# A change to a kernel

A Trainium2 kernel in raw Bass. Each change is traced through the code before it is run; then its result is given, and at the end why.

## The inputs

From the reference program:

~~~python
kernel_name = 'mk_adj_ffn_d1_adj_r2_6966b3'
~~~

The reference program's inputs, by name, type and shape:

~~~text
x: float32 [32, 256, 256]
adj: float32 [32, 256, 256]
L0_gnn_W1: float32 [256, 256]
L0_gnn_b1: float32 [256]
L0_gnn_W2: float32 [256, 256]
L0_gnn_b2: float32 [256]
L0_gnn_W3: float32 [256, 256]
L0_gnn_b3: float32 [256]
L0_ffn_W_hash: float32 [4, 256]
L0_ffn_W1: float32 [64, 256, 1024]
L0_ffn_b1: float32 [64, 1024]
L0_ffn_W2: float32 [64, 1024, 256]
L0_ffn_b2: float32 [64, 256]
~~~

## The kernel

This version passes the check below. Parts that the changes do not touch are left out, as marked.

~~~python
import concourse.bass as bass
from concourse import mybir
from contextlib import ExitStack
def gnn_then_hash_routed_experts(
    nc: bass.Bass,
    x: bass.AP,
    adj: bass.AP,
    gw1: bass.AP,
    gb1: bass.AP,
    gw2: bass.AP,
    gb2: bass.AP,
    gw3: bass.AP,
# ... lines 13 to 19 left out
):
# ... lines 21 to 23 left out
    i32 = mybir.dt.int32
    ALU = mybir.AluOpType
    ACT = mybir.ActivationFunctionType
    AX = mybir.AxisListType
    P = 128
    B, N, D = x.shape
    E, _, F = ew1.shape
    K = 2
    T = B * N
    CAP = -(-(T * K * 5) // (E * 4))
    EPS = 1e-5
    BUCKET_SCALE = 8.0
    PAIRS = B // 2
    TPP = 2 * N // P
    KD = D // P
    NT = T // P
    JF = F // P
    WIDTHS = [128, 192, 256, CAP]
    PLAIN = 192
    HIDDEN_RING = 4
# ... lines 44 to 65 stand in the diff
            return ctx.enter_context(nc.sbuf_tensor(name, shape, dt))
        def sem(name):
            return ctx.enter_context(nc.semaphore(name))
        ident = sb("ident", [P, P])
# ... lines 70 to 76 stand in the diff
            ones_f = sb1("ones_f", [P, P])
# ... lines 78 to 84 stand in the diff
            gw3_sb = sb1("gw3_sb", [P, KD, D])
            gb1_sb = sb1("gb1_sb", [P, KD])
            gb2_sb = sb1("gb2_sb", [P, KD])
# ... lines 88 to 98 stand in the diff
            s2 = sb1("s2", [P, 2, KD, D])
# ... lines 100 to 108 stand in the diff
            floor_i = sb1("floor_i", [P, 3, K * TPP], i32)
            floor_f = sb1("floor_f", [P, 3, K * TPP])
            bucket = sb1("bucket", [P, K * TPP])
            same = sb1("same", [P, TPP])
            onehot = sb1("onehot", [P, K, TPP, E], bf16)
# ... lines 114 to 123 stand in the diff
        w1_lo = sb("w1_lo", [P, KD, F], fp32r)
        h_hi = sb("h_hi", [P, JF, CAP], fp32r)
        h_lo = sb("h_lo", [P, JF, CAP], fp32r)
        hid = sb("hid", [P, HIDDEN_RING, CAP])
# ... lines 128 to 140 stand in the diff
        COUNTS = ps[:, 7, 0:E]
        XT_BANKS, H_BANK, H_BANKS, Y_BANK2 = ps[:, 0:2, :], 2, 4, 6
        def bank(b, g):
            return ps[:, 4 * g + b, :].rearrange("p (k n) -> p k n", k=2)
        def y_bank(c, m):
            return ps[0:m, Y_BANK2 + c // 2, (c % 2) * D:(c % 2) * D + D]
        S = {n: sem(n) for n in """
# ... lines 148 to 156 stand in the diff
        w1_loaded = [sem(f"w1_loaded{s}") for s in range(2)]
# ... lines 158 to 164 stand in the diff
            return 2 * j + u // 2 + HALF * (u % 2)
        def later(j, u, d):
            return j + (u + d) // U, (u + d) % U
        def uses(j, u):
            return 2 * j + u // 2 + 1
        def rounds_sent(eng, j, u, d):
            at, place = later(j, u, d)
            eng.wait_ge(y_sent[place], SENT * (at + 1))
# ... lines 173 to 197 left out
        def passed(eng):
            eng.sem_inc(S["passed"], 1)
        def is_first(i):
            return isinstance(i, int) and i == 0
        def is_last(i, n):
            return isinstance(i, int) and i == n - 1
        @block.sync
        def _(sp):
            def load_x(i):
                sp.dma_start(x_in[:, :, :], x_tok[bass.ds(i * 2 * N, 2 * N), :].rearrange(
                    "(t p) d -> p t d", p=P)).then_inc(S["x_loaded"], 16)
# ... lines 209 to 217 stand in the diff
            def load_w2(j, u, h):
                sp.dma_start(w2_half[:, h, :, :], ew2[expert(j, u), h * F // 2:(h + 1) * F // 2, :].rearrange(
                    "(f p) d -> p f d", p=P)).then_inc(w2_loaded[h], 16)
            def load_b2(j, u):
                sp.dma_start(eb2_bc[:, u % 2, :], eb2[expert(j, u), :].partition_broadcast(
# ... lines 223 to 226 left out
            with nc.allow_non_contiguous_dma(reason="256 bias values, once"):
                sp.dma_start(gb1_sb[:, :], gb1.rearrange("(k p) -> p k", p=P)).then_inc(S["consts_in"], 16)
                sp.dma_start(gb2_sb[:, :], gb2.rearrange("(k p) -> p k", p=P)).then_inc(S["consts_in"], 16)
            sp.dma_start(gw2_sb[:, :, :], gw2.rearrange("(k p) d -> p k d", p=P)).then_inc(S["consts_in"], 16)
            sp.dma_start(gw3_sb[:, :, :], gw3.rearrange("(k p) d -> p k d", p=P)).then_inc(S["consts_in"], 16)
            sp.dma_start(gb3_bc[:, :], gb3.partition_broadcast(P)).then_inc(S["consts_in"], 16)
            for k in range(K):
# ... lines 234 to 246 stand in the diff
                load_b2(0, u)
            def fill(j, u, n):
                sp.dma_start(rows_hbm[bass.ds(expert(j, u) * STRIDE + n, FILL), :],
                             empty_row[:, :]).then_inc(filled[u], 16)
            def load_rows(j, u, n):
# ... lines 252 to 254 left out
                def body(w):
# ... lines 256 to 259 left out
                    if rest:
                        sp.dma_start(xr[0:rest, u, full, :], rows_hbm[bass.ds(
                            row + full * P, rest), :]).then_inc(xr_loaded[u], 16 if full else 32)
                by_width(sp, n, body)
            sp.wait_ge(S["count_made"], 1)
            passed(sp)
# ... lines 266 to 271 stand in the diff
            def round_of_loads(j):
                n = first_counts if is_first(j) else counts_of(sp, mybir.EngineType.SP, j, 2)
                for u in range(U):
                    i = U * j + u
                    if not (is_last(j, E // U) and u >= 2):
                        fill(*later(j, u, 2), n[u + 2])
                    if not (is_first(j) and u < 2):
                        sp.wait_ge(S["hid_ps"], JF * (i - 1))
# ... lines 280 to 288 left out
                            load_w2(j, u, h)
                    if not (is_first(j) and u < 2):
                        sp.wait_ge(S["y_made"], i - 1)
                        load_b2(j, u)
# ... lines 293 to 305 stand in the diff
            nc.gpsimd.memset(ones_f[:, :], 1.0)
# ... lines 307 to 334 stand in the diff
                                        ALU.add).then_inc(S["pool_step"], 1)
                pool.wait_ge(S["pool_step"], 2 * i + 2)
                nc.gpsimd.tensor_tensor(run_cnt[:, :], run_cnt[:, :], two_cnt[:, 0, :], ALU.add).then_inc(S["pool_step"], 1)
                pool.wait_ge(S["pool_step"], 2 * i + 3)
# ... lines 339 to 344 stand in the diff
                    for t in range(TPP):
                        c = k * TPP + t
                        nc.gpsimd.indirect_dma_start(
# ... lines 348 to 384 stand in the diff
                with pool.If(n > PLAIN):
                    for q in range(4):
                        pool.wait_ge(S["w1_hi"], 2 * i + q // 2 + 1)
                        cols = slice(q * F // 4, (q + 1) * F // 4)
                        nc.gpsimd.tensor_tensor(w1_lo[:, :, cols], w1_sb[:, u % 2, :, cols],
                                                w1_hi[:, :, cols].bitcast(fp32), ALU.subtract).then_inc(S["w1_lo"], 1)
                with pool.Else():
                    pool.wait_ge(S["w1_hi"], 2 * i + 2)
                    passed(pool)
                    for q in range(4):
                        pool.drain().then_inc(S["w1_lo"], 1)
                pool.wait_ge(S["w2_hi"], 2 * i + 2)
                nc.gpsimd.tensor_tensor(w2_low[:, u % 2, JF // 2:, :], w2_half[:, 1, :, :],
                                        w2_hi[:, u % 2, JF // 2:, :].bitcast(fp32), ALU.subtract).then_inc(w2_lo[1], 1)
# ... lines 399 to 408 left out
        def _(act):
            act.wait_ge(S["consts_in"], 16 * N_CONSTS)
            def out_of_psum(to, frm, ready, done, g_no):
                act.wait_ge(ready, g_no + 1)
                nc.scalar.copy(to, frm).then_inc(done, 1)
            def relu_out(to, g, b, bias, ready, done, g_no):
                act.wait_ge(ready, g_no + 1)
                for hb in range(KD):
                    last = nc.scalar.activation(to[:, g, hb, :], bank(b, g)[:, hb, :], ACT.Relu,
                                                bias=bias[:, hb:hb + 1])
# ... lines 419 to 424 stand in the diff
                        act.wait_ge(S["o3_ps"], 2 * (i - 1) + g + 1)
                    out_of_psum(adj_t[:, g, :, :], bank(T_BANK, g), S["adj_t_ps"], S["adj_t_sb"], 2 * i + g)
                for g in range(2):
                    out_of_psum(y_t[:, g, :, :], bank(Y_BANK, g), S["y_ps"], S["y_sb"], 2 * i + g)
                for g in range(2):
                    relu_out(h1_t, g, H1_BANK, gb1_sb, S["h1_ps"], S["h1_sb"], 2 * i + g)
                for g in range(2):
# ... lines 432 to 440 stand in the diff
            def w2_hi_parts(j, u):
                i = U * j + u
                if not (is_first(j) and u < 2):
                    act.wait_ge(S["down_done"], i - 1)
                for h in range(2):
                    act.wait_ge(w2_loaded[h], 16 * (i + 1))
                    nc.scalar.copy(w2_hi[:, u % 2, h * JF // 2:(h + 1) * JF // 2, :],
                                   w2_half[:, h, :, :]).then_inc(S["w2_hi"], 1)
            w2_hi_parts(0, 0)
            def round_of_gelus(j):
                n = counts_of(act, mybir.EngineType.Activation, j, 0)
                for u in range(U):
                    i = U * j + u
                    bias = bass.ds(expert(j, u), 1)
                    def body(w):
                        for f in range(JF):
                            if f == 0 and w > PLAIN and not (is_first(j) and u == 0):
                                act.wait_ge(S["down_done"], i)
                            act.wait_ge(S["hid_ps"], JF * i + f + 1)
                            if not (is_first(j) and u == 0 and f < HIDDEN_RING):
                                act.wait_ge(S["hid_lo"], JF // 2 * i + (f - HIDDEN_RING) // 2 + 1)
                            h_ps = ps[:, H_BANK + f % H_BANKS, 0:w]
                            last = nc.scalar.activation(hid[:, f % HIDDEN_RING, 0:w], h_ps, ACT.Gelu,
                                                        bias=eb1_t[:, f, bias])
                            if w > PLAIN:
                                last = nc.scalar.activation(h_hi[:, f, 0:w], h_ps, ACT.Gelu, bias=eb1_t[:, f, bias])
                            last.then_inc(S["gelu_done"], 1)
                    by_width(act, n[u], body)
# ... lines 469 to 532 stand in the diff
                        last = nc.vector.tensor_tensor_reduce(
                            out=prod[:, c, :], in0=payload[:, 0, t, 0:D], in1=hash_bc[:, k, :], scale=1.0,
                            scalar=0.0, op0=ALU.mult, op1=ALU.add, accum_out=score[:, c:c + 1])
                step(last)
                step(nc.vector.tensor_scalar(floor_i[:, 0, :], score[:, :], BUCKET_SCALE, None, ALU.mult))
                step(nc.vector.tensor_copy(floor_f[:, 0, :], floor_i[:, 0, :]))
# ... lines 539 to 549 left out
                if not is_first(i):
                    dve.wait_ge(S["run_made"], i)
                nc.vector.tensor_tensor(tile_cnt[:, :, :], onehot[:, 0, :, :], onehot[:, 1, :, :],
                                        ALU.add).then_inc(S["cnt_made"], 1)
            def slots(i):
                dve.wait_ge(S["prefix_ps"], i + 1)
# ... lines 556 to 582 stand in the diff
                    assert made["n"] - at == PER_PAIR, (made["n"] - at, PER_PAIR)
                    made["base"], made["n"] = 0, made["n"] + (PAIRS - 3) * PER_PAIR
            pairs(dve, pair_of_graphs)
            slots(PAIRS - 1)
            dve.wait_ge(S["total_ps"], 1)
            nc.vector.tensor_scalar(count[:, :].rearrange("p (a h) -> p h a", h=2),
                                    COUNTS.rearrange("p (h a) -> p h a", h=2), float(CAP), None,
                                    ALU.min).then_inc(S["count_made"], 1)
            dve.wait_ge(S["count_made"], 1)
            passed(dve)
            def hidden_parts(j, u, n):
                i = U * j + u
                def body(w):
                    for g in range(JF // 2):
                        fs = slice(2 * g, 2 * g + 2)
                        ring = hid[:, 2 * g % HIDDEN_RING:2 * g % HIDDEN_RING + 2, 0:w]
                        if g == 0 and w <= PLAIN and not (is_first(j) and u == 0):
                            dve.wait_ge(S["down_done"], i)
                        dve.wait_ge(S["gelu_done"], JF * i + 2 * g + 2)
                        if w <= PLAIN:
                            nc.vector.tensor_copy(h_hi[:, fs, 0:w], ring).then_inc(S["hid_hi"], 1)
                        else:
                            dve.sem_inc(S["hid_hi"], 1)
                        dve.wait_ge(S["hid_hi"], JF // 2 * i + g + 1)
                        nc.vector.tensor_tensor(h_lo[:, fs, 0:w], ring, h_hi[:, fs, 0:w].bitcast(fp32),
                                                ALU.subtract).then_inc(S["hid_lo"], 1)
                by_width(dve, n, body)
            def next_operands(j, u, n):
                i = U * j + u
                def body(w):
                    if w > PLAIN:
                        dve.wait_ge(w1_loaded[u % 2], 16 * uses(j, u))
                        for h in range(2):
                            cols = slice(h * F // 2, (h + 1) * F // 2)
                            nc.vector.tensor_copy(w1_hi[:, :, cols], w1_sb[:, u % 2, :, cols]).then_inc(S["w1_hi"], 1)
                    else:
                        for h in range(2):
                            dve.drain().then_inc(S["w1_hi"], 1)
                    if not (is_first(j) and u < 2):
                        dve.wait_ge(S["hid_ps"], JF * (i - 1))
                    dve.wait_ge(S["xt_ps"], i + 1)
                    if w > PLAIN:
                        nc.vector.tensor_copy(xt_hi[:, u % 2, :, 0:w], XT_BANKS[:, :, 0:w]).then_inc(S["xt_hi"], 1)
                        dve.wait_ge(S["xt_hi"], i + 1)
                        nc.vector.tensor_tensor(xt_lo[:, u % 2, :, 0:w], XT_BANKS[:, :, 0:w],
                                                xt_hi[:, u % 2, :, 0:w].bitcast(fp32),
                                                ALU.subtract).then_inc(S["xt_sb"], 1)
                    else:
                        for k, done in enumerate((S["xt_hi"], S["xt_sb"])):
                            nc.vector.tensor_copy(xt[:, u % 2, k, 0:w], XT_BANKS[:, k, 0:w]).then_inc(done, 1)
                by_width(dve, n, body)
            def w2_lo_half(j, u):
                dve.wait_ge(S["w2_hi"], 2 * (U * j + u) + 1)
                nc.vector.tensor_tensor(w2_low[:, u % 2, 0:JF // 2, :], w2_half[:, 0, :, :],
# ... lines 637 to 657 stand in the diff
            def round_of_results(j):
                n = first_counts if is_first(j) else counts_of(dve, mybir.EngineType.DVE, j, 1)
                for u in range(U):
                    hidden_parts(j, u, n[u])
                    if not (is_last(j, E // U) and u == 3):
                        next_operands(*later(j, u, 1), n[u + 1])
# ... lines 664 to 680 stand in the diff
            pe.wait_ge(S["consts_in"], 16 * N_CONSTS)
            pe.wait_ge(S["eb1_loaded"], 16)
            def product(to, lhs, rhs, done):
                for b in range(KD):
                    for k in range(KD):
                        last = nc.tensor.matmul(to[:, b, :], lhs(k, b), rhs(k), start=(k == 0), stop=(k == KD - 1))
                last.then_inc(done, 1)
            def half(b):
                return slice(b * P, b * P + P)
            for f in range(JF):
                last = nc.tensor.transpose(ps[:, 3, f * E:f * E + E], eb1_in[:, f * P:f * P + P], ident[0:E, 0:E])
            last.then_inc(S["b1_ps"], 1)
            def prefix(i):
                pe.wait_ge(S["cnt_made"], i + 1)
                if not is_first(i):
                    pe.wait_ge(S["run_made"], i)
# ... lines 697 to 702 left out
                nc.tensor.matmul(PREFIX, ones_b[:, :], run_cnt[:, :].unsqueeze(1).to_broadcast([P, TPP, E]),
                                 start=False, stop=True).then_inc(S["prefix_ps"], 1)
            def pair_of_graphs(i):
                for g in range(2):
                    if g == 0:
                        pe.wait_ge(S["adj_loaded"], 16 * (i + 1))
                    for mb in range(KD):
                        for nb in range(KD):
                            last = nc.tensor.transpose(bank(T_BANK, g)[:, mb, half(nb)],
                                                       adj_in[:, 2 * g + nb, half(mb)], ident[:, :])
                    last.then_inc(S["adj_t_ps"], 1)
                for g in range(2):
                    pe.wait_ge(S["xn_made"], i + 1)
# ... lines 716 to 718 left out
                for g in range(2):
                    pe.wait_ge(S["y_sb"], 2 * i + g + 1)
                    if not is_first(i):
                        pe.wait_ge(S["x1_made"], 2 * (i - 1) + g + 1)
                    product(bank(H1_BANK, g), lambda k, b: gw1_sb[:, k, half(b)],
                            lambda k: y_t[:, g, k, :], S["h1_ps"])
                for g in range(2):
                    pe.wait_ge(S["h1_sb"], 2 * i + g + 1)
                    if is_first(i):
                        pe.wait_ge(S["b1_sb"], 1)
                    elif g == 0:
                        pe.wait_ge(S["prefix_read"], i)
# ... lines 731 to 748 left out
            pe.wait_ge(S["run_made"], PAIRS)
            nc.tensor.matmul(COUNTS, ones_b[:, :], run_cnt[:, :], start=True, stop=True).then_inc(S["total_ps"], 1)
            pe.wait_ge(S["count_made"], 1)
            passed(pe)
            def rows_in(j, u):
                pe.wait_ge(xr_loaded[u], 32 * (j + 1))
                if not (is_first(j) and u == 0):
                    pe.wait_ge(S["xt_sb"], U * j + u)
                for c, m in blocks(CAP):
                    for k in range(KD):
                        last = nc.tensor.transpose(XT_BANKS[:, k, c * P:c * P + m], xr[0:m, u, c, half(k)],
                                                   ident[0:m, 0:m])
                last.then_inc(S["xt_ps"], 1)
            def up(j, u, w):
                i = U * j + u
                pe.wait_ge(w1_loaded[u % 2], 16 * uses(j, u))
                pe.wait_ge(S["xt_sb"], i + 1)
                for f in range(JF):
                    if w > PLAIN:
                        pe.wait_ge(S["w1_lo"], 4 * i + f // 2 + 1)
                    if not (is_first(j) and u == 0 and f < H_BANKS):
                        pe.wait_ge(S["gelu_done"], JF * i + f + 1 - H_BANKS)
# ... lines 771 to 776 left out
                    for at, (lhs, rhs) in enumerate(parts):
                        last = nc.tensor.matmul(to, lhs, rhs, start=(at == 0), stop=(at == len(parts) - 1))
                    last.then_inc(S["hid_ps"], 1)
            def down(j, u, w):
                i = U * j + u
                if not (is_first(j) and u == 0):
                    pe.wait_ge(S["y_made"], i)
                for c, m in blocks(w):
                    for f in range(JF):
                        if c == 0 and f % (JF // 2) == 0:
                            pe.wait_ge(w2_lo[f // (JF // 2)], i + 1)
                        if c == 0 and f % 2 == 0:
                            pe.wait_ge(S["hid_lo"], JF // 2 * i + f // 2 + 1)
                        for at, (hp, wp) in enumerate(((h_hi, w2_hi), (h_hi, w2_low), (h_lo, w2_hi))):
                            last = nc.tensor.matmul(y_bank(c, m), hp[:, f, c * P:c * P + m],
                                                    wp[:, u % 2, f, :], start=(f == 0 and at == 0),
                                                    stop=(f == JF - 1 and at == 2))
                last.then_inc(S["down_done"], 1)
            rows_in(0, 0)
            def round_of_products(j):
                n = counts_of(pe, mybir.EngineType.PE, j, 0)
                for u in range(U):
                    def body(w):
                        up(j, u, w)
                        if not (is_last(j, E // U) and u == 3):
                            rows_in(*later(j, u, 1))
                        down(j, u, w)
                    by_width(pe, n[u], body)
# ... lines 805 to 811 stand in the diff
    from concourse import mybir as _mybir
    from concourse.bass_utils import run_bass_kernel_spmd as _run
    nc = _bacc.Bacc("TRN2", target_bir_lowering=False, num_devices=1)
    arrays, args = {}, []
    for name in _INS:
        a = _np.ascontiguousarray(inputs[name])
        arrays[f"in_{name}_dram"] = a
        args.append(nc.dram_tensor(f"in_{name}_dram", a.shape, _mybir.dt.from_np(a.dtype), kind="ExternalInput").ap())
    for i, (shape, dtype) in enumerate(_OUTS):
        dt = _mybir.dt.from_np(_np.dtype(dtype))
        args.append(nc.dram_tensor(f"out_{i}_dram", shape, dt, kind="ExternalOutput").ap())
# ... lines 823 to 826 stand in the diff
~~~

## The check

Each version is built for the chip and then run in the instruction-level simulator with its race detector on. The run must end, and the outputs must be finite and agree with the reference within bounds. A version can fail by a data race, a semaphore race, a deadlock, NaN or inf, wrong values, a read of memory that it has not written, or a refusal by the build. The simulator fills memory that was never written with NaN and refuses most reads of bytes that still belong to an earlier tile. The race detector takes semaphore waits and drains, with what follows from them, as order. Queue order serves between TensorE's matmuls and transposes, except in the row-tile case below; on another engine it does not order a compute instruction's write after an earlier compute instruction's read, whatever the distance. It also counts as data races, when nothing orders them, two engines on one PSUM bank and 32-partition quadrant, reads included; two matmuls from different row tiles of one tiling mode into one bank and quadrant; and two Pool instructions in which different Q7 cores both read or both write the same 16 partitions, the cores being counted from each operand's start partition. A wait on an engine's compute instruction covers its earlier compute instructions. Most reads of SBUF or PSUM bytes last written under another tensor's name are refused, padding included.

## Change 1, to the kernel above

~~~diff
--- before.py
+++ after.py
@@ -44,22 +44,18 @@
     FILL = P
     STRIDE = CAP + FILL
     CB = -(-CAP // P)
+    SPARE = CB * P
     ROW = D + 4
-    NONE = float(1 << 20)
+    ID, WEIGHT = D, D + 1
+    DROPPED = float(1 << 20)
     U = 4
     HALF = E // 2
-    LOADED = 16
-    SENT = 48
-    G = KD * F // (K * D)
-    LAST = NT // G
-    ZROWS = 8
+    SENT = 16 * CB
     def blocks(w):
         return [(c, min(P, w - c * P)) for c in range(-(-w // P))]
     rows_hbm = nc.dram_tensor("expert_rows", (E * STRIDE, ROW), fp32, kind="Internal").ap()
-    pairs_hbm = nc.dram_tensor("pair_results", (T * K, D), fp32, kind="Internal").ap()
     x_tok = x.rearrange("b n d -> (b n) d")
     adj_tok = adj.rearrange("b n m -> (b n) m")
-    out_tok = out.rearrange("b n d -> (b n) d")
     ctx = ExitStack()
     with ctx:
         def sb(name, shape, dt=fp32):
@@ -70,7 +66,7 @@
         eb1_t = sb("eb1_t", [P, JF, E])
         empty_row = sb("empty_row", [FILL, ROW])
         count = sb("count", [P, E], i32)
-        x1 = sb("x1", [P, NT, D])
+        spare_no = sb("spare_no", [P, CB])
         with ExitStack() as first:
             def sb1(name, shape, dt=fp32):
                 return first.enter_context(nc.sbuf_tensor(name, shape, dt))
@@ -78,7 +74,7 @@
             ones_b = sb1("ones_b", [P, P], bf16)
             before = sb1("before", [P, P], bf16)
             expert_no = sb1("expert_no", [P, E])
-            pair_id = sb1("pair_id", [P, PAIRS, K, TPP], i32)
+            token_no = sb1("token_no", [P, PAIRS, TPP])
             minus_half = sb1("minus_half", [P, TPP])
             gw1_sb = sb1("gw1_sb", [P, KD, D])
             gw2_sb = sb1("gw2_sb", [P, KD, D])
@@ -88,11 +84,11 @@
             gb3_bc = sb1("gb3_bc", [P, D])
             hash_bc = sb1("hash_bc", [P, K, D])
             eb1_in = sb1("eb1_in", [E, F])
-            zeros_t = sb1("zeros", [P, ZROWS * D])
             x_in = sb1("x_in", [P, TPP, D])
             adj_in = sb1("adj_in", [P, TPP, N])
             xn = sb1("xn", [P, TPP, D])
-            xb3_t = sb1("xb3", [P, TPP, D])
+            xb3 = sb1("xb3", [P, TPP, D])
+            x1 = sb1("x1", [P, TPP, D])
             adj_t = sb1("adj_t", [P, 2, KD, N])
             y_t = sb1("y_t", [P, 2, KD, N])
             h1_t = sb1("h1_t", [P, 2, KD, N])
@@ -100,9 +96,10 @@
             h2_t = sb1("h2_t", [P, 2, KD, N])
             s3 = sb1("s3", [P, 2, KD, D])
             stats = sb1("stats", [P, TPP, 6])
-            mv = sb1("mv", [P, TPP, 2])
-            var_e = sb1("var_e", [P, TPP])
-            rstd = sb1("rstd", [P, 4, TPP])
+            mv = sb1("mv", [P, 2, TPP, 2])
+            var_e = sb1("var_e", [P, 2, TPP])
+            rstd = sb1("rstd", [P, 2, 4, TPP])
+            shift = sb1("shift", [P, TPP])
             payload = sb1("payload", [P, K, TPP, ROW])
             prod = sb1("prod", [P, K * TPP, D])
             score = sb1("score", [P, K * TPP])
@@ -114,10 +111,10 @@
             tile_cnt = sb1("tile_cnt", [P, TPP, E], bf16)
             two_cnt = sb1("two_cnt", [P, 2, E], bf16)
             run_cnt = sb1("run_cnt", [P, E], bf16)
-            picked_t = sb1("picked", [P, K * TPP * E])
+            picked = sb1("picked", [P, K * TPP * E])
             pos = sb1("pos", [P, 3, K * TPP])
+            both = sb1("both", [P, 2, TPP])
             slot = sb1("slot", [P, K * TPP], i32)
-        zeros, xb3, picked = zeros_t[:, :], xb3_t[:, :, :], picked_t[:, :]
         w2_hi = sb("w2_hi", [P, 2, JF, D], fp32r)
         w2_low = sb("w2_low", [P, 2, JF, D], fp32r)
         w1_hi = sb("w1_hi", [P, KD, F], fp32r)
@@ -128,13 +125,14 @@
         xt_hi = sb("xt_hi", [P, 2, KD, CAP], fp32r)
         xt_lo = sb("xt_lo", [P, 2, KD, CAP], fp32r)
         xt = sb("xt", [P, 2, KD, CAP])
+        y_sum = sb("y_sum", [P, CB, D])
         y_out = sb("y_out", [P, 2, CB, D])
+        row_no = sb("row_no", [P, 2, CB])
+        row_i = sb("row_i", [P, U, CB], i32)
         xr = sb("xr", [P, U, CB, ROW])
         eb2_bc = sb("eb2_bc", [P, 2, D])
         w2_half = sb("w2_half", [P, 2, JF // 2, D])
         w1_sb = sb("w1_sb", [P, 2, KD, F])
-        pr_in = w1_sb[:, :, :, :].rearrange("p s k (t d) -> p s (k t) d", d=2 * D).rearrange(
-            "p s t (k d) -> p s t k d", k=K)
         ps = ctx.enter_context(nc.psum_tensor("ps", [P, 8, 512], fp32))
         T_BANK, Y_BANK, H1_BANK, S2_BANK, H2_BANK, S3_BANK, O3_BANK = 0, 1, 2, 3, 0, 1, 2
         PREFIX = ps[:, 3, 0:TPP * E]
@@ -148,9 +146,9 @@
             adj_loaded x_loaded consts_in eb1_loaded consts_made
             adj_t_ps y_ps h1_ps s2_ps h2_ps s3_ps o3_ps
             adj_t_sb y_sb h1_sb s2_sb h2_sb s3_sb x1_made
-            xn_made xb3_made x_free var_made rough_made cnt_made prefix_ps prefix_read run_made
-            slots_made rows_sent pairs_zeroed total_ps count_made b1_ps b1_sb dve_step pool_step
-            xt_ps xt_sb hid_ps gelu_done hid_hi hid_lo down_done xt_hi w1_hi w1_lo w2_hi y_made summed stored passed""".split()}
+            xn_made xb3_made scale_made var_made rough_made cnt_made prefix_ps prefix_read run_made
+            slots_made rows_made rows_copied rows_sent x1_stored spare_zeroed rows_known y_summed total_ps count_made b1_ps b1_sb dve_step pool_step
+            xt_ps xt_sb hid_ps gelu_done hid_hi hid_lo down_done xt_hi w1_hi w1_lo w2_hi y_made passed""".split()}
         y_sent = [sem(f"y_sent{u}") for u in range(U)]
         filled = [sem(f"filled{u}") for u in range(U)]
         xr_loaded = [sem(f"xr_loaded{u}") for u in range(U)]
@@ -158,7 +156,6 @@
         w2_loaded = [sem(f"w2_loaded{h}") for h in range(2)]
         w2_lo = [sem(f"w2_lo{h}") for h in range(2)]
         b2_loaded = [sem(f"b2_loaded{s}") for s in range(2)]
-        pr_loaded = [sem(f"pr_loaded{s}") for s in range(2)]
         N_CONSTS = 8
         block = ctx.enter_context(nc.Block())
         def expert(j, u):
@@ -209,9 +206,10 @@
             def load_adj(i):
                 sp.dma_start(adj_in[:, :, :], adj_tok[bass.ds(i * 2 * N, 2 * N), :].rearrange(
                     "(t p) d -> p t d", p=P)).then_inc(S["adj_loaded"], 16)
-            def zero_pairs(i):
-                sp.dma_start(pairs_hbm[bass.ds(i * P * ZROWS, P * ZROWS), :].rearrange(
-                    "(p r) d -> p (r d)", p=P), zeros).then_inc(S["pairs_zeroed"], 16)
+            def store_x1(i):
+                sp.wait_ge(S["x1_made"], 2 * i + 2)
+                sp.dma_start(out[bass.ds(i * 2 * N, 2 * N), :].rearrange("(t p) d -> p t d", p=P),
+                             x1[:, :, :]).then_inc(S["x1_stored"], 16)
             def load_w1(j, u):
                 sp.dma_start(w1_sb[:, u % 2, :, :], ew1[expert(j, u)].rearrange(
                     "(k p) f -> p k f", p=P)).then_inc(w1_loaded[u % 2], 16)
@@ -234,13 +232,16 @@
                 sp.dma_start(hash_bc[:, k, :], w_hash[k, :].partition_broadcast(P)).then_inc(S["consts_in"], 16)
             sp.dma_start(eb1_in[:, :], eb1).then_inc(S["eb1_loaded"], 16)
             sp.wait_ge(S["consts_made"], 1)
+            sp.dma_start(out[T:T + SPARE, :].rearrange("(c p) d -> p c d", p=P),
+                         xr[:, 0, :, 0:D]).then_inc(S["spare_zeroed"], 16)
             with sp.Fori(1, PAIRS) as i:
                 sp.wait_ge(S["adj_t_ps"], 2 * i)
                 load_adj(i)
-                sp.wait_ge(S["x_free"], 2 * i)
+                sp.wait_ge(S["xn_made"], i)
+                sp.wait_ge(S["xb3_made"], i)
                 load_x(i)
-                zero_pairs(i - 1)
-            zero_pairs(PAIRS - 1)
+                store_x1(i - 1)
+            store_x1(PAIRS - 1)
             for u in range(2):
                 load_w1(0, u)
                 load_w2(0, 0, u)
@@ -266,6 +267,7 @@
             first_counts = counts_of(sp, mybir.EngineType.SP, 0, 2)
             fill(0, 0, first_counts[0])
             fill(0, 1, first_counts[1])
+            sp.wait_ge(S["spare_zeroed"], 16)
             sp.wait_ge(S["rows_sent"], 16 * K * NT)
             passed(sp)
             load_rows(0, 0, first_counts[0])
@@ -293,13 +295,6 @@
             rounds(sp, round_of_loads)
             for u in range(U):
                 sp.wait_ge(y_sent[u], SENT * (E // U))
-            pair_rows = pairs_hbm.rearrange("(t k) d -> t (k d)", k=K)
-            with sp.Fori(0, LAST // 2) as q:
-                for s in range(2):
-                    sp.wait_ge(S["summed"], 2 * q + s + 1)
-                    sp.dma_start(pr_in[:, s, :, :, :].rearrange("p t k d -> p t (k d)"),
-                                 pair_rows[bass.ds((2 * q + s) * G * P, G * P), :].rearrange(
-                                     "(t p) d -> p t d", p=P)).then_inc(pr_loaded[s], 16)
         @block.gpsimd
         def _(pool):
             nc.gpsimd.memset(xr[:, :, :, :], 0.0)
@@ -307,28 +302,28 @@
             nc.gpsimd.memset(ones_b[:, :], 1.0)
             nc.gpsimd.memset(run_cnt[:, :], 0.0)
             nc.gpsimd.memset(minus_half[:, :], -0.5)
-            nc.gpsimd.memset(zeros, 0.0)
-            nc.gpsimd.memset(payload[:, :, :, :], 0.0)
+            nc.gpsimd.memset(payload[:, :, :, :], 1.0 / K)
             nc.gpsimd.memset(empty_row[:, :], 0.0).then_inc(S["pool_step"], 1)
             pool.wait_ge(S["pool_step"], 1)
-            nc.gpsimd.memset(empty_row[:, D:D + 1].bitcast(i32), T * K)
+            nc.gpsimd.memset(empty_row[:, ID:ID + 1], float(T))
             nc.gpsimd.affine_select(out=ident[:, :], in_=ones_f[:, :], compare_op=ALU.is_equal, fill=0.0, base=0,
                                     pattern=[[-1, P]], channel_multiplier=1)
             nc.gpsimd.affine_select(out=before[:, :], in_=ones_b[:, :], compare_op=ALU.is_gt, fill=0.0, base=0,
                                     pattern=[[1, P]], channel_multiplier=-1)
             nc.gpsimd.iota(expert_no[:, :], pattern=[[1, E]], base=0, channel_multiplier=0,
                            allow_small_or_imprecise_dtypes=True)
-            nc.gpsimd.iota(pair_id[:, :, :, :], pattern=[[TPP * P * K, PAIRS], [1, K], [P * K, TPP]], base=0,
-                           channel_multiplier=K).then_inc(S["consts_made"], 1)
+            nc.gpsimd.iota(spare_no[:, :], pattern=[[P, CB]], base=0, channel_multiplier=1,
+                           allow_small_or_imprecise_dtypes=True)
+            nc.gpsimd.iota(token_no[:, :, :], pattern=[[TPP * P, PAIRS], [P, TPP]], base=0, channel_multiplier=1,
+                           allow_small_or_imprecise_dtypes=True).then_inc(S["consts_made"], 1)
             pool.wait_ge(S["consts_in"], 16 * N_CONSTS)
             def add_b3(i):
                 pool.wait_ge(S["x_loaded"], 16 * (i + 1))
                 if not is_first(i):
                     pool.wait_ge(S["x1_made"], 2 * i)
-                nc.gpsimd.tensor_tensor(xb3, x_in[:, :, :], gb3_bc[:, :].unsqueeze(1).to_broadcast([P, TPP, D]),
+                nc.gpsimd.tensor_tensor(xb3[:, :, :], x_in[:, :, :],
+                                        gb3_bc[:, :].unsqueeze(1).to_broadcast([P, TPP, D]),
                                         ALU.add).then_inc(S["xb3_made"], 1)
-                pool.wait_ge(S["xb3_made"], i + 1)
-                pool.sem_inc(S["x_free"], 1)
             def count_pair(i):
                 pool.wait_ge(S["prefix_ps"], i + 1)
                 nc.gpsimd.tensor_tensor(two_cnt[:, :, :], tile_cnt[:, 0:2, :], tile_cnt[:, 2:4, :],
@@ -339,6 +334,7 @@
                 nc.gpsimd.tensor_tensor(run_cnt[:, :], run_cnt[:, :], two_cnt[:, 1, :], ALU.add).then_inc(S["run_made"], 1)
                 pool.wait_ge(S["run_made"], i + 1)
             def send_rows(i):
+                pool.wait_ge(S["rows_copied"], i + 1)
                 pool.wait_ge(S["slots_made"], i + 1)
                 passed(pool)
                 for k in range(K):
@@ -348,37 +344,40 @@
                             out=rows_hbm, out_offset=bass.IndirectOffsetOnAxis(ap=slot[:, c:c + 1], axis=0),
                             in_=payload[:, k, t, :], in_offset=None, bounds_check=E * STRIDE - 1,
                             oob_is_err=False).then_inc(S["rows_sent"], 16)
-            def rough_rstd(n):
+            def rough_rstd(which, n):
                 pool.wait_ge(S["var_made"], n)
-                nc.gpsimd.tensor_tensor(rstd[:, 0, :], var_e[:, :], minus_half[:, :], ALU.pow).then_inc(
-                    S["rough_made"], 1)
-            rough_rstd(1)
+                nc.gpsimd.tensor_tensor(rstd[:, which, 0, :], var_e[:, which, :], minus_half[:, :],
+                                        ALU.pow).then_inc(S["rough_made"], 1)
+            rough_rstd(0, 1)
             def pair_of_graphs(i):
+                if not is_first(i):
+                    rough_rstd(1, 2 * i + 1)
                 add_b3(i)
+                if not is_last(i, PAIRS):
+                    rough_rstd(0, 2 * i + 2)
                 if not is_first(i):
                     count_pair(i - 1)
-                if not is_last(i, PAIRS):
-                    rough_rstd(2 * i + 2)
-                if not is_first(i):
                     send_rows(i - 1)
-                rough_rstd(2 * i + 3 if not is_last(i, PAIRS) else 2 * PAIRS)
             pairs(pool, pair_of_graphs)
+            rough_rstd(1, 2 * PAIRS)
             count_pair(PAIRS - 1)
             send_rows(PAIRS - 1)
-            pool.wait_ge(S["pairs_zeroed"], 16 * PAIRS)
+            pool.wait_ge(S["x1_stored"], 16 * PAIRS)
+            pool.wait_ge(S["spare_zeroed"], 16)
             pool.wait_ge(S["count_made"], 1)
             passed(pool)
             def send_results(j, u, n):
                 def body(w):
+                    if not (is_first(j) and u == 0):
+                        rounds_sent(pool, j, u, -1)
                     pool.wait_ge(S["y_made"], U * j + u + 1)
                     passed(pool)
                     cs = blocks(w)
                     for c, m in cs:
                         nc.gpsimd.indirect_dma_start(
-                            out=pairs_hbm, out_offset=bass.IndirectOffsetOnAxis(
-                                ap=xr[0:m, u, c, D:D + 1].bitcast(i32), axis=0),
-                            in_=y_out[0:m, u % 2, c, :], in_offset=None, bounds_check=T * K - 1,
-                            oob_is_err=False).then_inc(y_sent[u], SENT - 16 * (len(cs) - 1) if c == 0 else 16)
+                            out=out, out_offset=bass.IndirectOffsetOnAxis(ap=row_i[0:m, u, c:c + 1], axis=0),
+                            in_=y_out[0:m, u % 2, c, :], in_offset=None, bounds_check=T + SPARE - 1,
+                            compute_op=ALU.add).then_inc(y_sent[u], SENT - 16 * (len(cs) - 1) if c == 0 else 16)
                 by_width(pool, n, body)
             def lo_parts(j, u, n):
                 i = U * j + u
@@ -419,6 +418,13 @@
                 last.then_inc(done, 1)
             act.wait_ge(S["b1_ps"], 1)
             nc.scalar.copy(eb1_t[:, :, :].rearrange("p f e -> p (f e)"), ps[:, 3, :]).then_inc(S["b1_sb"], 1)
+            def normalise(i):
+                act.wait_ge(S["scale_made"], i + 1)
+                for t in range(TPP):
+                    last = nc.scalar.activation(xn[:, t, :], x_in[:, t, :], ACT.Identity,
+                                                scale=rstd[:, 0, 3, t:t + 1], bias=shift[:, t:t + 1])
+                last.then_inc(S["xn_made"], 1)
+            normalise(0)
             def pair_of_graphs(i):
                 for g in range(2):
                     if not is_first(i):
@@ -432,9 +438,16 @@
                     out_of_psum(s2[:, g, :, :], bank(S2_BANK, g), S["s2_ps"], S["s2_sb"], 2 * i + g)
                 for g in range(2):
                     relu_out(h2_t, g, H2_BANK, gb2_sb, S["h2_ps"], S["h2_sb"], 2 * i + g)
+                if not is_first(i):
+                    act.wait_ge(S["rows_made"], i)
+                    nc.scalar.copy(payload[:, 1, :, 0:D], payload[:, 0, :, 0:D]).then_inc(S["rows_copied"], 1)
                 for g in range(2):
                     out_of_psum(s3[:, g, :, :], bank(S3_BANK, g), S["s3_ps"], S["s3_sb"], 2 * i + g)
+                if not is_last(i, PAIRS):
+                    normalise(i + 1)
             pairs(act, pair_of_graphs)
+            act.wait_ge(S["rows_made"], PAIRS)
+            nc.scalar.copy(payload[:, 1, :, 0:D], payload[:, 0, :, 0:D]).then_inc(S["rows_copied"], 1)
             act.wait_ge(S["count_made"], 1)
             act.wait_ge(S["b1_sb"], 1)
             passed(act)
@@ -469,64 +482,61 @@
                     if not (is_last(j, E // U) and u == 3):
                         w2_hi_parts(*later(j, u, 1))
             rounds(act, round_of_gelus)
-            with act.Fori(0, LAST) as q:
-                act.wait_ge(S["summed"], q + 3)
-                act.dma_start(out_tok[bass.ds(q * G * P, G * P), :].rearrange("(t p) d -> p t d", p=P),
-                              x1[:, bass.ds(q * G, G), :]).then_inc(S["stored"], 16)
-            act.wait_ge(S["stored"], 16 * LAST)
         @block.vector
         def _(dve):
-            PER_PAIR = 6 + 17 + 3
+            PER_PAIR = 6 + 4 + 16
             made = {"base": 0, "n": 0}
             def step(ins):
                 made["n"] += 1
                 ins.then_inc(S["dve_step"], 1)
                 dve.wait_ge(S["dve_step"], made["base"] + made["n"])
-            def norm_scale(src, n_norm):
+            def variances(which, src):
                 for t in range(TPP):
                     last = nc.vector.bn_stats(stats[:, t, :], src(t))
                 step(last)
                 passed(dve)
                 for t in range(TPP):
-                    last = nc.vector.bn_aggr(mv[:, t, :], stats[:, t, :])
+                    last = nc.vector.bn_aggr(mv[:, which, t, :], stats[:, t, :])
                 step(last)
-                nc.vector.tensor_scalar(var_e[:, :], mv[:, :, 1], EPS, None, ALU.add).then_inc(S["var_made"], 1)
+                nc.vector.tensor_scalar(var_e[:, which, :], mv[:, which, :, 1], EPS, None,
+                                        ALU.add).then_inc(S["var_made"], 1)
+            def scales(which, n_norm):
+                r = rstd[:, which, :, :]
                 dve.wait_ge(S["rough_made"], n_norm)
-                step(nc.vector.tensor_tensor(rstd[:, 1, :], rstd[:, 0, :], rstd[:, 0, :], ALU.mult))
-                step(nc.vector.tensor_tensor(rstd[:, 2, :], rstd[:, 1, :], var_e[:, :], ALU.mult))
-                step(nc.vector.tensor_scalar(rstd[:, 1, :], rstd[:, 2, :], -0.5, 1.5, ALU.mult, ALU.add))
-                step(nc.vector.tensor_tensor(rstd[:, 3, :], rstd[:, 0, :], rstd[:, 1, :], ALU.mult))
-            def first_norm(i, n_norm):
+                step(nc.vector.tensor_tensor(r[:, 1, :], r[:, 0, :], r[:, 0, :], ALU.mult))
+                step(nc.vector.tensor_tensor(r[:, 2, :], r[:, 1, :], var_e[:, which, :], ALU.mult))
+                step(nc.vector.tensor_scalar(r[:, 1, :], r[:, 2, :], -0.5, 1.5, ALU.mult, ALU.add))
+                step(nc.vector.tensor_tensor(r[:, 3, :], r[:, 0, :], r[:, 1, :], ALU.mult))
+            def first_variances(i):
                 dve.wait_ge(S["x_loaded"], 16 * (i + 1))
-                norm_scale(lambda t: x_in[:, t, :], n_norm)
-                if not is_first(i):
-                    dve.wait_ge(S["y_ps"], 2 * i)
-                for t in range(TPP):
-                    last = nc.vector.tensor_scalar(xn[:, t, :], x_in[:, t, :], mv[:, t, 0:1], rstd[:, 3, t:t + 1],
-                                                   ALU.subtract, ALU.mult)
-                last.then_inc(S["xn_made"], 1)
-                dve.wait_ge(S["xn_made"], i + 1)
-                dve.sem_inc(S["x_free"], 1)
+                if not is_first(i):
+                    dve.wait_ge(S["xn_made"], i)
+                variances(0, lambda t: x_in[:, t, :])
+            def first_scales(i, n_norm):
+                scales(0, n_norm)
+                nc.vector.scalar_tensor_tensor(out=shift[:, :], in0=mv[:, 0, :, 0], scalar=-1.0,
+                                               in1=rstd[:, 0, 3, :], op0=ALU.mult,
+                                               op1=ALU.mult).then_inc(S["scale_made"], 1)
             def residual(i):
                 dve.wait_ge(S["xb3_made"], i + 1)
+                if not is_first(i):
+                    dve.wait_ge(S["x1_stored"], 16 * i)
                 for g in range(2):
                     dve.wait_ge(S["o3_ps"], 2 * i + g + 1)
-                    nc.vector.tensor_tensor(x1[:, bass.ds(TPP * i + 2 * g, 2), :], bank(O3_BANK, g),
+                    nc.vector.tensor_tensor(x1[:, 2 * g:2 * g + 2, :], bank(O3_BANK, g),
                                             xb3[:, 2 * g:2 * g + 2, :], ALU.add).then_inc(S["x1_made"], 1)
                 dve.wait_ge(S["x1_made"], 2 * i + 2)
                 passed(dve)
             def second_norm(i):
-                norm_scale(lambda t: x1[:, bass.ds(TPP * i + t, 1), :], 2 * i + 3 if not is_last(i, PAIRS)
-                           else 2 * PAIRS)
+                variances(1, lambda t: x1[:, t, :])
+                scales(1, 2 * i + 3 if not is_last(i, PAIRS) else 2 * PAIRS)
                 if not is_first(i):
                     dve.wait_ge(S["rows_sent"], 16 * K * TPP * i)
-                nc.vector.tensor_copy(payload[:, :, :, D:D + 1].rearrange("p k t o -> p k (t o)").bitcast(i32),
-                                      pair_id[:, bass.ds(i, 1), :, :].rearrange("p o k t -> p (o k) t"))
                 for t in range(TPP):
-                    last = nc.vector.tensor_scalar(payload[:, 0, t, 0:D], x1[:, bass.ds(TPP * i + t, 1), :],
-                                                   mv[:, t, 0:1], rstd[:, 3, t:t + 1], ALU.subtract, ALU.mult)
-                step(last)
-                nc.vector.tensor_copy(payload[:, 1, :, 0:D], payload[:, 0, :, 0:D])
+                    last = nc.vector.tensor_scalar(payload[:, 0, t, 0:D], x1[:, t, :], mv[:, 1, t, 0:1],
+                                                   rstd[:, 1, 3, t:t + 1], ALU.subtract, ALU.mult)
+                last.then_inc(S["rows_made"], 1)
+                dve.wait_ge(S["rows_made"], i + 1)
                 for k in range(K):
                     for t in range(TPP):
                         c = k * TPP + t
@@ -556,27 +566,38 @@
                 if not is_first(i):
                     dve.wait_ge(S["rows_sent"], 16 * K * TPP * i)
                 nc.vector.tensor_tensor(
-                    picked.rearrange("p (k c) -> p k c", k=K),
+                    picked[:, :].rearrange("p (k c) -> p k c", k=K),
                     onehot[:, :, :, :].rearrange("p k t e -> p k (t e)"),
                     PREFIX.unsqueeze(1).to_broadcast([P, K, TPP * E]), ALU.mult).then_inc(S["prefix_read"], 1)
                 dve.wait_ge(S["prefix_read"], i + 2)
-                step(nc.vector.tensor_reduce(pos[:, 0, :], picked.rearrange("p (c e) -> p c e", e=E), AX.X, ALU.add))
+                step(nc.vector.tensor_reduce(pos[:, 0, :], picked[:, :].rearrange("p (c e) -> p c e", e=E), AX.X, ALU.add))
                 step(nc.vector.tensor_tensor(pos[:, 0, TPP:2 * TPP], pos[:, 0, TPP:2 * TPP], same[:, :], ALU.add))
                 nc.vector.scalar_tensor_tensor(out=pos[:, 1, :], in0=bucket[:, :], scalar=float(STRIDE),
                                                in1=pos[:, 0, :], op0=ALU.mult, op1=ALU.add)
-                step(nc.vector.tensor_scalar(pos[:, 2, :], pos[:, 0, :], float(CAP), NONE, ALU.is_ge, ALU.mult))
-                nc.vector.tensor_tensor(slot[:, :], pos[:, 1, :], pos[:, 2, :], ALU.add).then_inc(S["slots_made"], 1)
+                nc.vector.tensor_scalar(pos[:, 2, :], pos[:, 0, :], float(CAP), DROPPED, ALU.is_ge, ALU.mult)
+                step(nc.vector.scalar_tensor_tensor(out=both[:, 0, :], in0=pos[:, 0, TPP:2 * TPP], scalar=float(CAP),
+                                                    in1=same[:, :], op0=ALU.is_lt, op1=ALU.mult))
+                nc.vector.tensor_scalar(both[:, 1, :], same[:, :], float(T), None, ALU.mult)
+                number = token_no[:, bass.ds(i, 1), :].rearrange("p o t -> p (o t)")
+                nc.vector.tensor_scalar(payload[:, 0, :, WEIGHT], both[:, 0, :], 1.0 / K, 1.0 / K, ALU.mult, ALU.add)
+                nc.vector.tensor_copy(payload[:, 0, :, ID], number)
+                step(nc.vector.tensor_tensor(slot[:, :], pos[:, 1, :], pos[:, 2, :], ALU.add))
+                nc.vector.tensor_tensor(payload[:, 1, :, ID], both[:, 1, :], number,
+                                        ALU.max).then_inc(S["slots_made"], 1)
                 dve.wait_ge(S["slots_made"], i + 1)
             dve.sem_inc(S["prefix_read"], 1)
-            first_norm(0, 1)
+            first_variances(0)
+            first_scales(0, 1)
             def pair_of_graphs(i):
                 at = made["n"]
                 if not isinstance(i, int):
                     made["base"] = (i - 1) * PER_PAIR
+                if not is_last(i, PAIRS):
+                    first_variances(i + 1)
                 if not is_first(i):
                     slots(i - 1)
                 if not is_last(i, PAIRS):
-                    first_norm(i + 1, 2 * i + 2)
+                    first_scales(i + 1, 2 * i + 2)
                 residual(i)
                 second_norm(i)
                 if not isinstance(i, int):
@@ -637,21 +658,36 @@
                                         w2_hi[:, u % 2, 0:JF // 2, :].bitcast(fp32), ALU.subtract).then_inc(w2_lo[0], 1)
             def results_out(j, u, n):
                 i = U * j + u
+                ids = xr[:, u, :, ID:ID + 1].rearrange("p c o -> p (c o)")
+                dve.wait_ge(S["xt_ps"], i + 1)
+                nc.vector.scalar_tensor_tensor(out=row_no[:, u % 2, :], in0=ids, scalar=float(T),
+                                               in1=spare_no[:, :], op0=ALU.is_ge, op1=ALU.mult).then_inc(S["rows_known"], 1)
+                if not (is_first(j) and u < 2):
+                    rounds_sent(dve, j, u, -2)
+                dve.wait_ge(S["rows_known"], i + 1)
+                nc.vector.tensor_tensor(row_i[:, u, :], row_no[:, u % 2, :], ids, ALU.add)
+                def weigh(c, m):
+                    return nc.vector.tensor_scalar(y_out[0:m, u % 2, c, :], y_sum[0:m, c, :],
+                                                   xr[0:m, u, c, WEIGHT:WEIGHT + 1], None, ALU.mult)
                 def waits():
                     dve.wait_ge(b2_loaded[u % 2], 16 * uses(j, u))
-                    if not (is_first(j) and u < 2):
-                        rounds_sent(dve, j, u, -2)
                     dve.wait_ge(S["down_done"], i + 1)
                 with dve.If(n < P + 1):
                     waits()
-                    nc.vector.tensor_tensor(y_out[:, u % 2, 0, :], y_bank(0, P), eb2_bc[:, u % 2, :],
-                                            ALU.add).then_inc(S["y_made"], 1)
+                    nc.vector.tensor_tensor(y_sum[:, 0, :], y_bank(0, P), eb2_bc[:, u % 2, :],
+                                            ALU.add).then_inc(S["y_summed"], 1)
+                    dve.wait_ge(S["y_summed"], i + 1)
+                    weigh(0, P).then_inc(S["y_made"], 1)
                 with dve.Else():
                     waits()
-                    nc.vector.tensor_tensor(y_out[:, u % 2, 0:2, :], ps[:, Y_BANK2, :].rearrange("p (c d) -> p c d", c=2),
+                    nc.vector.tensor_tensor(y_sum[:, 0:2, :], ps[:, Y_BANK2, :].rearrange("p (c d) -> p c d", c=2),
                                             eb2_bc[:, u % 2, :].unsqueeze(1).to_broadcast([P, 2, D]), ALU.add)
-                    nc.vector.tensor_tensor(y_out[0:CAP - 2 * P, u % 2, 2, :], y_bank(2, CAP - 2 * P),
-                                            eb2_bc[0:CAP - 2 * P, u % 2, :], ALU.add).then_inc(S["y_made"], 1)
+                    nc.vector.tensor_tensor(y_sum[0:CAP - 2 * P, 2, :], y_bank(2, CAP - 2 * P),
+                                            eb2_bc[0:CAP - 2 * P, u % 2, :], ALU.add).then_inc(S["y_summed"], 1)
+                    dve.wait_ge(S["y_summed"], i + 1)
+                    for c, m in blocks(CAP):
+                        last = weigh(c, m)
+                    last.then_inc(S["y_made"], 1)
             first_counts = counts_of(dve, mybir.EngineType.DVE, 0, 1)
             next_operands(0, 0, first_counts[0])
             w2_lo_half(0, 0)
@@ -664,17 +700,6 @@
                         w2_lo_half(*later(j, u, 1))
                     results_out(j, u, n[u])
             rounds(dve, round_of_results)
-            dve.sem_inc(S["summed"], 2)
-            base = made["n"]
-            with dve.Fori(0, LAST // 2) as q:
-                for s in range(2):
-                    dve.wait_ge(pr_loaded[s], 16 * (q + 1))
-                    nc.vector.tensor_tensor(pr_in[:, s, :, 0, :], pr_in[:, s, :, 0, :], pr_in[:, s, :, 1, :],
-                                            ALU.add).then_inc(S["dve_step"], 1)
-                    dve.wait_ge(S["dve_step"], base + 2 * q + s + 1)
-                    tiles = x1[:, bass.ds((2 * q + s) * G, G), :]
-                    nc.vector.scalar_tensor_tensor(out=tiles, in0=pr_in[:, s, :, 0, :], scalar=1.0 / K, in1=tiles,
-                                                   op0=ALU.mult, op1=ALU.add).then_inc(S["summed"], 1)
         @block.tensor
         def _(pe):
             pe.wait_ge(S["consts_made"], 1)
@@ -805,7 +830,7 @@
             rounds(pe, round_of_products)
 _INS = ['x', 'adj', 'L0_gnn_W1', 'L0_gnn_b1', 'L0_gnn_W2', 'L0_gnn_b2', 'L0_gnn_W3', 'L0_gnn_b3',
         'L0_ffn_W_hash', 'L0_ffn_W1', 'L0_ffn_b1', 'L0_ffn_W2', 'L0_ffn_b2']
-_OUTS = [((32, 256, 256), 'float32')]
+_OUTS = [((32 * 256 + 384, 256), 'float32')]
 def kernel(**inputs):
     import numpy as _np
     import concourse.bacc as _bacc
@@ -823,4 +848,4 @@
     gnn_then_hash_routed_experts(nc, *args)
     r = _run(nc, [arrays], core_ids=[0])
     got = tuple(r.results[0][f"out_{i}_dram"] for i in range(len(_OUTS)))
-    return got[0]
+    return got[0][:32 * 256].reshape(32, 256, 256)
~~~

### Trace

**Step 1. Hunks in order.**
- Constants: `SPARE`, `ID`, `WEIGHT`, `DROPPED`; `SENT = 16 * CB`. `pairs_hbm` and `out_tok` go.
- `x1` becomes per-pair inside `first`. `spare_no`, `token_no`, `shift`, `both` are new; `zeros` goes; `mv`, `var_e`, `rstd` gain a norm index.
- `y_sum`, `row_no`, `row_i` are new; `pr_in` goes.
- Semaphores `scale_made`, `rows_made`, `rows_copied`, `x1_stored`, `spare_zeroed`, `rows_known`, `y_summed` are new.
- SP: `store_x1`, a spare-row store, new waits before `load_x`, final sum loop removed.
- Pool: new constants, `rough_rstd(which, n)` reordered, accumulating `send_results`.
- ACT: `normalise`, payload copy, output loop removed.
- DVE: norms split, slots extended, `results_out` weighs rows.
- Output has 384 more rows.

**Step 2. Sizes.** The 8192 tokens and `SPARE` = 384 give CB = 3. The copy of all of `ps[:, 3, :]` gives JF\*E = 512. E = 64 then gives CAP = 320, F = 1024, PAIRS = 16, TPP = 4. `SENT` stays 48.

**Step 3. DVE step count.** The first norm has 2+4 steps. Slots has reduce, add, `both`, `slot`: 4. The second norm has 6+10, since the payload step became `rows_made`. `PER_PAIR` is 26, so the assertion and `base` agree.

**Step 4. Rsqrt handshake.** `var_made` is 1 after `first_variances(0)`, 2i+2 after `first_variances(i+1)`, 2i+3 after `second_norm(i)`, and 32 at the last. Pool gives 1; then 2 in pair 0; then 2i+1 and 2i+2 in pair i; finally 32. `second_norm(i)` wants 2i+3, given at the start of Pool pair i+1; the last wants 32, given after the loop. All match.

**Step 5. Can the first loop lock?**
- Pair 0: `first_variances(1)` wants `x_loaded` 32. SP needs `adj_t_ps` 2, `xn_made` 1 (`normalise(0)`, after `scale_made` 1) and `xb3_made` 1 (Pool, before `rough_rstd(0, 2)`). All come without DVE pair 0.
- Middle pair i: SP iteration i+1 first passes `store_x1(i-1)`, `store_x1` being issued in iteration i and waiting for `x1_made` 2i, from DVE pair i-1. `xn_made` i+1 is from the end of ACT pair i-1; `xb3_made` i+1 is early in Pool pair i. Pool's earlier `send_rows(i-2)` needs `rows_copied` i-1 from ACT pair i-1, whose `rows_made` is from DVE pair i-2.
- `second_norm(i)` needs `send_rows(i-1)`, which has `rows_made` i already and `slots_made` i from earlier in the same DVE pair. `residual(i)` needs the store issued in SP iteration i.
- Last pair: no further load; `store_x1(15)` follows the loop. No cycle appears. The exact place of `prefix` in the PE body is left out and unchanged.

**Step 6. Reuse in the loop.** `x_in` is read by DVE, ACT and Pool. `xn_made` follows `scale_made`, which follows DVE's statistics; `xb3_made` covers Pool. ACT rewrites `xn` only after `s3_ps` of that pair, hence after PE's `y` product. `mv[:, 0]`, `shift` and `rstd[:, 0, 3]` are rewritten after `dve.wait_ge(S["xn_made"], i)`. `x1` is rewritten after `x1_stored` 16\*i and the DVE wait on `rows_made`. `payload` half 0 is rewritten after `rows_sent`; ACT's copy follows through `rows_made`. Each side has a wait.

**Step 7. Slots.** `both[:, 0]` and `pos[:, 1:3]` precede a step before `slot` and the weight read them. `both[:, 1]` precedes the `slot` step before `ALU.max`. A same-expert token whose second row is kept gets weight 1 on the first row and ID 8192 on the second; if the second is dropped, the weight is 0.5. The second half keeps 0.5 from the memset. The total matches x1 + (y0+y1)/2.

**Step 8. SBUF aliasing.** Is early-cleared `xr` now on top of first-phase tensors? `first` sums to about 81,200 bytes. Before `xr`: 16384+16384+8192+8192+10240+10240+5120\*4+3072+6144+72 = 99,400. `xr` and the weight buffers lie clear, and dropping the 64 KiB `x1` frees space.

**Step 9. `x1` under `w1_hi`.** `x1` starts near byte 31,300 and ends near 35,400; `w1_hi` is 32768 to 40960. For n > 192, DVE writes it after only `w1_loaded[0]`, with no DVE wait on the sixteenth `x1_stored`. Does anything order the last store's read? `load_w1(0, 0)` is issued on the same SP queue after `store_x1(15)`. The Trainium skill's DMA page says that within one engine's queue a later descriptor's completion guarantees earlier ones finished reading, though not writing. Both transfers have 128 partitions outermost, so k = 16 for both, and the full count of 16 covers every engine. Only a read is at stake here. Whether the detector models this is less certain; the old `zeros` source, near bytes 15,100 to 23,300, lay under `w2_low`, which DVE wrote behind a similar later load. `w2_low` over `x1` at u = 1 is written by Pool after `x1_stored` 256.

**Step 10. Accumulating output.** The skill's DMA page warns that an accumulate beside another access of the same bytes loses data, and that indices within one DMA must be unique. Pool waits for all `x1_stored` and for `spare_zeroed`; between experts `rounds_sent(pool, j, u, -1)` waits for 48 per use. The blocks of one expert run together, but a token appears once per expert, and ID-8192 rows go to T + c\*128 + p. Rows from n up to the width are filled with ID 8192, at most 128 of them. The largest index is 8575, equal to `bounds_check`. Accumulate from GpSimd is legal.

**Step 11. Second-phase buffers.** `y_sum` is rewritten at i after `down_done` i+1; PE's `down` waited for `y_made` i, so the previous `weigh` is complete. `y_out` and `row_i` are covered by `rounds_sent(dve, j, u, -2)`, chained by Pool's serial sends. `row_no` is read before a waited `y_summed`. Pool's `y_made` wait covers the `row_i` write. Spare zeroing reads `xr[:, 0]`, and SP waits for `spare_zeroed` before `load_rows`. The guard for reloading `xr` is in left-out lines; the old offset read from `xr` lasted until the send ended, later than the new reads.

**Step 12. Operands.** `scale` and `bias` of `Identity` are fp32 [P, 1] in SBUF. The integer output of `row_i` is exact, being below 2^24. `token_no` and `spare_no` are written by Pool before `consts_made` and reach DVE through `rough_made`.

**Step 13. Weighing.** No certain fault is found. The riskiest accesses are DVE's `w1_hi` write over `x1`, closed by SP queue order before `w1_loaded[0]`, and the concurrent accumulates, closed by unique rows and `rounds_sent(pool, j, u, -1)`. The forecast is a pass, with a data race as the main alternative.

Verdict before the run: it passes the check (chance of passing: 76 in 100).

### Result

The version passed the check.

## Why change 1 passed

A near version failed with a data race:

~~~text
RaceCondition: Single-core race (core 0)
READ(out_0_dram) without proper synchronization with prior op WRITE(out_0_dram) that updates y_sent2 to 208, but this READ only waited on y_sent2 >= 192. Both are SDMA packets (numbered per (queue, engine) ring, over the whole run, in the order their producers registered them): prior is packet #164 on SWDGE queue 0 (qPoolDynamic) engine 3; current is packet #165 on SWDGE queue 0 (qPoolDynamic) engine 3: same ring (engine 3), but no packet from #164 up to (not including) #165 carries DMB, and a bit on the later packet itself orders nothing before it. Remedy: DMB on the earlier packet (or one be [cut]
[cut]
~~~

From that version to this one (the hunks that bear on the fault; one other is left out):

~~~diff
--- before.py
+++ after.py
@@ -45,4 +45,5 @@
     STRIDE = CAP + FILL
     CB = -(-CAP // P)
+    SPARE = CB * P
     ROW = D + 4
     ID, WEIGHT = D, D + 1
@@ -66,5 +67,5 @@
         empty_row = sb("empty_row", [FILL, ROW])
         count = sb("count", [P, E], i32)
-        lane = sb("lane", [P, 1])
+        spare_no = sb("spare_no", [P, CB])
         with ExitStack() as first:
             def sb1(name, shape, dt=fp32):
@@ -232,5 +233,6 @@
             sp.dma_start(eb1_in[:, :], eb1).then_inc(S["eb1_loaded"], 16)
             sp.wait_ge(S["consts_made"], 1)
-            sp.dma_start(out[T:T + P, :], xr[:, 0, 0, 0:D]).then_inc(S["spare_zeroed"], 16)
+            sp.dma_start(out[T:T + SPARE, :].rearrange("(c p) d -> p c d", p=P),
+                         xr[:, 0, :, 0:D]).then_inc(S["spare_zeroed"], 16)
             with sp.Fori(1, PAIRS) as i:
                 sp.wait_ge(S["adj_t_ps"], 2 * i)
@@ -311,5 +313,5 @@
             nc.gpsimd.iota(expert_no[:, :], pattern=[[1, E]], base=0, channel_multiplier=0,
                            allow_small_or_imprecise_dtypes=True)
-            nc.gpsimd.iota(lane[:, :], pattern=[[1, 1]], base=0, channel_multiplier=1,
+            nc.gpsimd.iota(spare_no[:, :], pattern=[[P, CB]], base=0, channel_multiplier=1,
                            allow_small_or_imprecise_dtypes=True)
             nc.gpsimd.iota(token_no[:, :, :], pattern=[[TPP * P, PAIRS], [P, TPP]], base=0, channel_multiplier=1,
@@ -375,5 +377,5 @@
                         nc.gpsimd.indirect_dma_start(
                             out=out, out_offset=bass.IndirectOffsetOnAxis(ap=row_i[0:m, u, c:c + 1], axis=0),
-                            in_=y_out[0:m, u % 2, c, :], in_offset=None, bounds_check=T + P - 1,
+                            in_=y_out[0:m, u % 2, c, :], in_offset=None, bounds_check=T + SPARE - 1,
                             compute_op=ALU.add).then_inc(y_sent[u], SENT - 16 * (len(cs) - 1) if c == 0 else 16)
                 by_width(pool, n, body)
@@ -659,6 +661,6 @@
                 ids = xr[:, u, :, ID:ID + 1].rearrange("p c o -> p (c o)")
                 dve.wait_ge(S["xt_ps"], i + 1)
-                nc.vector.tensor_scalar(row_no[:, u % 2, :], ids, float(T), lane[:, 0:1], ALU.is_ge,
-                                        ALU.mult).then_inc(S["rows_known"], 1)
+                nc.vector.scalar_tensor_tensor(out=row_no[:, u % 2, :], in0=ids, scalar=float(T),
+                                               in1=spare_no[:, :], op0=ALU.is_ge, op1=ALU.mult).then_inc(S["rows_known"], 1)
                 if not (is_first(j) and u < 2):
                     rounds_sent(dve, j, u, -2)
@@ -829,5 +831,5 @@
 _INS = ['x', 'adj', 'L0_gnn_W1', 'L0_gnn_b1', 'L0_gnn_W2', 'L0_gnn_b2', 'L0_gnn_W3', 'L0_gnn_b3',
         'L0_ffn_W_hash', 'L0_ffn_W1', 'L0_ffn_b1', 'L0_ffn_W2', 'L0_ffn_b2']
-_OUTS = [((32 * 256 + 128, 256), 'float32')]
+_OUTS = [((32 * 256 + 384, 256), 'float32')]
 def kernel(**inputs):
     import numpy as _np
~~~

The risky place is the accumulating send of one expert. It has one to three block DMAs, and where there are more than one they go out with no wait between them, so their destination rows must be disjoint. Rows with ID 8192 are fillers or the second row of a token whose two hashes agree, so they can stand in any block.

Here `in1=spare_no[:, :], op0=ALU.is_ge, op1=ALU.mult`, with `pattern=[[P, CB]]`, sends them to T + 128c + p. The near version multiplied by `lane[:, 0:1]`, giving T + p in every block. Two blocks with a spare row on one partition then met.

The message fits. From 192 (four uses of 48), 208 is the +16 of block 0 in a three-block send for u = 2. The READ, likely block 1 or 2 of the same expert, had only waited for 192. The named ring order did not serve.

Between experts, `rounds_sent(pool, j, u, -1)` waits for the full 48 per use. Real token rows are unique within an expert, because `ALU.max` turns the twin's ID into 8192.

The deciding rule is in the message and in the Trainium skill's DMA page: an accumulate must wait for an earlier DMA on the same bytes. In the near version the colliding spare rows would be discarded. Its effect on a chip was not run.

The trace in hindsight. The forecast was right. Step 10 decided it: rows "go to T + c\*128 + p", and each send waits for the previous expert. Step 13 also named these accumulates among the riskiest accesses, closed by unique rows.

One number in step 10 is false: "The largest index is 8575". The last block has 64 rows, so the largest index sent is 8192 + 256 + 63 = 8511. The value 8575 is only `bounds_check`.

Step 9 left open whether the detector accepts SP queue order for `x1` under `w1_hi`. No race was reported, but the run does not show whether expert 0 exceeded 192 rows. Step 11's reload guard for `xr` and step 5's place of `prefix` rested on left-out lines.

To carry over. When accumulating indirect DMAs are issued back to back without waits, check that their destination rows are disjoint across the DMAs as well as within each, dummy rows for padding and duplicates included.
